# Rescheduling the normalisation stages inside the feed-forward phase, and reworking its GpSimd waits and scatter-completion signalling

A Trainium2 kernel in raw Bass, reviewed for correctness before it was run.

## The reference

~~~python
import numpy as np
import jax
import jax.numpy as jnp
def _softmax(x, axis=-1):
    return jax.nn.softmax(x, axis=axis)
def _gelu(x):
    return jax.nn.gelu(x, approximate=True)
def _silu(x):
    return jax.nn.silu(x)
def _sigmoid(x):
    return jax.nn.sigmoid(x)
def _layernorm(x, axis=-1, eps=1e-05):
    m = jnp.mean(x, axis=axis, keepdims=True)
    v = jnp.var(x, axis=axis, keepdims=True)
    return (x - m) / jnp.sqrt(v + eps)
def _scatter_add(tgt, idx, src, axis=0):
    return tgt.at[idx].add(src)
def _segment_sum(src, seg, n):
    return jax.ops.segment_sum(src, seg, n)
kernel_name = 'mk_seq_postln_d1_jaxref_r4_00a8a4'
def setup_inputs(seed: int=0):
    np.random.seed(seed)
    _w = jnp.asarray
    def _L0_attn_setup():
        import jax, jax.numpy as jnp
        import numpy as np
        import math
        D_MODEL = 1024
        NUM_HEADS = 32
        NUM_KV_HEADS = 8
        HEAD_DIM = D_MODEL // NUM_HEADS
        GROUP = NUM_HEADS // NUM_KV_HEADS
        SEQ_LEN = 512
        BATCH = 2
        ROPE_THETA = 10000.0
        def apply_rope(x, start_pos=0):
            b, h, s, hd = x.shape
            inv_freq = 1.0 / ROPE_THETA ** (jnp.arange(0, hd, 2, dtype=jnp.float32) / hd)
            pos = jnp.arange(start_pos, start_pos + s, dtype=jnp.float32)
            ang = pos[:, None] * inv_freq[None, :]
            cos = jnp.cos(ang).astype(x.dtype)
            sin = jnp.sin(ang).astype(x.dtype)
            xr = x[..., 0::2]
            xi = x[..., 1::2]
            out_r = xr * cos - xi * sin
            out_i = xr * sin + xi * cos
            return jnp.stack([out_r, out_i], axis=-1).reshape(b, h, s, hd)
        key = jax.random.key(seed)
        ks = jax.random.split(key, 5)
        qkv_dim = HEAD_DIM * (NUM_HEADS + 2 * NUM_KV_HEADS)
        scale = 1.0 / math.sqrt(D_MODEL)
        return {'x': jax.random.normal(ks[0], (BATCH, SEQ_LEN, D_MODEL), jnp.float32), 'w_qkv': jax.random.normal(ks[1], (qkv_dim, D_MODEL), jnp.float32) * scale, 'b_qkv': jax.random.normal(ks[2], (qkv_dim,), jnp.float32) * 0.01, 'w_o': jax.random.normal(ks[3], (D_MODEL, D_MODEL), jnp.float32) * scale, 'b_o': jax.random.normal(ks[4], (D_MODEL,), jnp.float32) * 0.01}
    _L0_attn_in = _L0_attn_setup()
    def _L0_ffn_setup():
        import jax, jax.numpy as jnp
        import numpy as np
        B, L, H, Dh, M = (4, 512, 16, 64, 256)
        D = H * Dh
        key = jax.random.key(seed)
        kx, ku, kd, kp = jax.random.split(key, 4)
        x = jax.random.normal(kx, (B, L, D), dtype=jnp.float32)
        up = jax.random.normal(ku, (H, Dh, M), dtype=jnp.float32)
        down = jax.random.normal(kd, (H, M, Dh), dtype=jnp.float32)
        perm = jax.random.permutation(kp, D)
        return {'x': x, 'up': up, 'down': down, 'perm': perm}
    _L0_ffn_in = _L0_ffn_setup()
    _d = {'L0_attn_x': _L0_attn_in['x'], 'L0_attn_w_qkv': _L0_attn_in['w_qkv'], 'L0_attn_b_qkv': _L0_attn_in['b_qkv'], 'L0_attn_w_o': _L0_attn_in['w_o'], 'L0_attn_b_o': _L0_attn_in['b_o'], 'L0_ffn_up': _L0_ffn_in['up'], 'L0_ffn_down': _L0_ffn_in['down'], 'L0_ffn_perm': _L0_ffn_in['perm']}
    _x0 = _d['L0_attn_x']
    _d['L0_attn_x'] = jax.random.normal(jax.random.fold_in(jax.random.key(seed), 1), (2, 2048, 1024), dtype=_x0.dtype)
    del _x0
    return _d
def reference(L0_attn_x, L0_attn_w_qkv, L0_attn_b_qkv, L0_attn_w_o, L0_attn_b_o, L0_ffn_up, L0_ffn_down, L0_ffn_perm):
    def _L0_attn_ref(x, w_qkv, b_qkv, w_o, b_o):
        import jax, jax.numpy as jnp
        import numpy as np
        import math
        D_MODEL = 1024
        NUM_HEADS = 32
        NUM_KV_HEADS = 8
        HEAD_DIM = D_MODEL // NUM_HEADS
        GROUP = NUM_HEADS // NUM_KV_HEADS
        SEQ_LEN = 512
        BATCH = 2
        ROPE_THETA = 10000.0
        def apply_rope(x, start_pos=0):
            b, h, s, hd = x.shape
            inv_freq = 1.0 / ROPE_THETA ** (jnp.arange(0, hd, 2, dtype=jnp.float32) / hd)
            pos = jnp.arange(start_pos, start_pos + s, dtype=jnp.float32)
            ang = pos[:, None] * inv_freq[None, :]
            cos = jnp.cos(ang).astype(x.dtype)
            sin = jnp.sin(ang).astype(x.dtype)
            xr = x[..., 0::2]
            xi = x[..., 1::2]
            out_r = xr * cos - xi * sin
            out_i = xr * sin + xi * cos
            return jnp.stack([out_r, out_i], axis=-1).reshape(b, h, s, hd)
        bs, seq_len, d_model = x.shape
        qkv = x @ w_qkv.T + b_qkv
        q_dim = NUM_HEADS * HEAD_DIM
        kv_dim = NUM_KV_HEADS * HEAD_DIM
        q, k, v = jnp.split(qkv, [q_dim, q_dim + kv_dim], axis=-1)
        q = q.reshape(bs, seq_len, NUM_HEADS, HEAD_DIM).transpose(0, 2, 1, 3)
        k = k.reshape(bs, seq_len, NUM_KV_HEADS, HEAD_DIM).transpose(0, 2, 1, 3)
        v = v.reshape(bs, seq_len, NUM_KV_HEADS, HEAD_DIM).transpose(0, 2, 1, 3)
        q = apply_rope(q, 0)
        k = apply_rope(k, 0)
        k = jnp.repeat(k, GROUP, axis=1)
        v = jnp.repeat(v, GROUP, axis=1)
        scores = jnp.einsum('bhqd,bhkd->bhqk', q, k) / math.sqrt(HEAD_DIM)
        causal = jnp.tril(jnp.ones((seq_len, seq_len), dtype=bool))
        scores = jnp.where(causal[None, None, :, :], scores, jnp.float32(-1e+20))
        attn = jax.nn.softmax(scores, axis=-1)
        out = jnp.einsum('bhqk,bhkd->bhqd', attn, v)
        out = out.transpose(0, 2, 1, 3).reshape(bs, seq_len, d_model)
        return out @ w_o.T + b_o
    def _L0_ffn_ref(x, up, down, perm):
        import jax, jax.numpy as jnp
        import numpy as np
        B, L, H, Dh, M = (4, 512, 16, 64, 256)
        D = H * Dh
        b, l, Dm = x.shape
        h, d = (up.shape[0], up.shape[1])
        unperm = jnp.argsort(perm)
        t = x.reshape(b * l, Dm)
        t = t[:, perm]
        t = t.reshape(b * l, h, d)
        t = jnp.einsum('bhd,hdm->bhm', t, up)
        t = jax.nn.gelu(t, approximate=False)
        t = jnp.einsum('bhm,hmd->bhd', t, down)
        t = t.reshape(b * l, h * d)
        t = t[:, unperm]
        out = t.reshape(b, l, Dm)
        return out
    x = L0_attn_x
    x = _layernorm(x + _L0_attn_ref(x, L0_attn_w_qkv, L0_attn_b_qkv, L0_attn_w_o, L0_attn_b_o), axis=-1)
    x = _layernorm(x + _L0_ffn_ref(x, L0_ffn_up, L0_ffn_down, L0_ffn_perm), axis=-1)
    return x
_drawn_inputs = setup_inputs
def setup_inputs(seed=0):
    import zlib
    import numpy as np
    out = dict(_drawn_inputs(seed))
    spreads = {}
    factors = {'L0_attn_b_qkv': 4.73, 'L0_attn_b_o': 5.895}
    for name, (base, spread) in spreads.items():
        noise = np.random.default_rng([zlib.crc32(name.encode()), seed]).standard_normal(out[name].shape)
        drawn = base * np.exp(spread * noise) if base else spread * noise
        out[name] = jnp.asarray(drawn.astype(out[name].dtype))
    for name, factor in factors.items():
        out[name] = (out[name] * factor).astype(out[name].dtype)
    return out
~~~

## The kernel before

This version deadlocked:

~~~text
DeadlockException: Deadlock detected!
simulate(): machine quiescent with 9 timeline(s) still parked — deadlock:
  core 0 I-10202: parked on DeviceAcquire { device: Engine { engine: DVE, component: WAIT_STAGE }, role: OTHER, parts: DeviceParts { mask: 65535, mode: 0 } }
  core 0 I-8332: parked on SemWait { wait: SyncWait { sync_type: semaphore, id: 165, ant_name: Some("norm_centre_2"), wait_mode: sem_ge_reg, wait_value: None, wait_reg: Some("Activation_tmp_8329") }, receive_overhead_ns: 8 }
  core 0 I-8334: parked on DeviceAcquire { device: Engine { engine: Activation, component: WAIT_STAGE }, role: OTHER, parts: DeviceParts { mask: 65535, mode: 0 } }
  core 0 I-8736: parked on SemWait { wait: SyncWait { sync_type: semaphore, id: 166, ant_name: Some("norm_squared_2"), wait_mode: sem_ge_reg, wait_value: None, wait_reg: Some("Pool_tmp_8716") }, receive_overhead_ns: 35 }
  core 0 I-8738: parked on DeviceAcquire { device: Engine { engine: Pool, component: WAIT_STAGE }, role: OTHER, parts: DeviceParts { mask: 65535, mode: 0 } }
  core 0 I-9122: parked on SemWait { wait: SyncWait { sync_type: semaphore, id: 181, ant_name: Some("down_ready"), wait_mode: sem_ge_reg, wait_value: None, wait_reg: Some("DVE_tmp_9119") }, receive_overhead_ns: 7 }
  core 0 I-9123: parked on DeviceAcquire { device: Engine { engine: DVE, component: WAIT_STAGE }, role: OTHER, parts: DeviceParts { mask: 65535, mode: 0 } }
[cut]
~~~

Parts that the change does not touch are left out, as marked.

~~~python
from contextlib import ExitStack
import concourse.bass as bass
import numpy as np
from concourse import mybir
from concourse.alu_op_type import AluOpType as ALU
F32 = mybir.dt.float32
F32R = mybir.dt.float32r
I32 = mybir.dt.int32
U32 = mybir.dt.uint32
ACT = mybir.ActivationFunctionType
AX = mybir.AxisListType
P = 128
B, S, D = 2, 2048, 1024
T = B * S
H, KV, HD = 32, 8, 32
HALF = HD // 2
CH = 512
NCH = T // CH
CPB = S // CH
KT = D // P
NKV = KV * HD
QK_PAIRS = (H + KV) * HALF // P
HPT = P // HALF
EPS = 1e-5
LOWEST = -3.0e38
FH, FD, FM = 16, 64, 256
DMA = 16
def ds(start, size):
    return bass.ds(start, size)
def project(nc, xT, wqkvT, bias_qk, bias_v, cos, sin, qk_halves, v_keys):
    with ExitStack() as ctx:
        def sb(name, shape, dt):
            return ctx.enter_context(nc.sbuf_tensor(name, shape, dt))
        def sem(name):
            return ctx.enter_context(nc.semaphore(name))
        NW = 2 * QK_PAIRS * P + NKV
        w_hi = sb("w_hi", [P, KT, NW], F32R)
        w_lo = sb("w_lo", [P, KT, NW], F32R)
        x_in = sb("x_in", [P, KT, CH], F32)
        w_in = x_in[:, 0:6, :].rearrange("p a c -> p (a c)").rearrange("p (s n) -> p s n", s=2)
        x_hi = sb("x_hi", [P, 2, KT, CH], F32R)
        x_lo = sb("x_lo", [P, 2, KT, CH], F32R)
        trig = sb("trig", [P, 2, CH], F32)
        prod = sb("prod", [P, 4, CH], F32)
        rot = prod[:, 0:2, :]
        halves = sb("halves", [P, 4, CH], F32R)
        v_out = sb("v_out", [P, 2, NKV], F32)
        bqk = sb("bqk", [P, 2 * QK_PAIRS], F32)
        bv = sb("bv", [P, NKV], F32)
        ps_qk = ctx.enter_context(nc.psum_tensor("ps_qk", [P, 2, 2, CH], F32))
        ps_v = ctx.enter_context(nc.psum_tensor("ps_v", [P, 2, CH], F32))
        bias_in = sem("bias_in")
        w_loaded = [sem(f"w_loaded{i}") for i in range(2)]
        w_hi_done = sem("w_hi_done")
        w_split = sem("w_split")
        x_loaded = sem("x_loaded")
        x_hi_done = sem("x_hi_done")
        x_split = sem("x_split")
# ... lines 59 to 69 left out
        ITER = NCH // 2
        @block.sync
        def _(sp):
            sp.dma_start(bqk[:, :], bias_qk).then_inc(bias_in, DMA)
            sp.dma_start(bv[:, :], bias_v.rearrange("(a n) -> a n", a=1).to_broadcast([P, NKV])).then_inc(bias_in, DMA)
            for k in range(KT):
                if k >= 2:
                    sp.wait_ge(w_split, k - 1)
                sp.dma_start(w_in[:, k % 2, :], wqkvT[k * P:(k + 1) * P, :]).then_inc(w_loaded[k % 2], DMA)
            sp.sem_inc(qk_stored, 4 * DMA)
            for i in range(2):
                sp.sem_inc(v_stored[i], DMA)
            sp.wait_ge(x_split, 1)
            sp.dma_start(x_in[:, :, :], xT[:, 0:CH].rearrange("(k p) t -> p k t", p=P)).then_inc(x_loaded, DMA)
            with sp.Fori(0, ITER) as it:
                for u in range(2):
# ... lines 86 to 90 left out
                    sp.wait_ge(x_split, c + 2)
                    sp.dma_start(x_in[:, :, :], xT[:, ds(((c + 1) % NCH) * CH, CH)]
                                 .rearrange("(k p) t -> p k t", p=P)).then_inc(x_loaded, DMA)
                    for j in range(QK_PAIRS):
# ... lines 95 to 99 left out
                    for t in range(CH // P):
                        sp.wait_ge(v_added, c * 4 + t + 5)
                        sp.dma_start(v_keys[ds(c // CPB, 1), :, :, ds((c % CPB) * 4 + t, 1), :]
                                     .rearrange("b g p k d -> p (b g) (k d)"),
                                     v_out[:, t % 2, :].rearrange("p (g d) -> p g d", d=HD)).then_inc(v_stored[t % 2], DMA)
            sp.wait_ge(qk_stored, 4 * DMA * (NCH * QK_PAIRS + 1))
            for i in range(2):
                sp.wait_ge(v_stored[i], DMA * (NCH * 2 + 1))
            sp.wait_ge(x_loaded, DMA * (NCH + 1))
        @block.scalar
        def _(act):
# ... lines 111 to 130 left out
        def _(pool):
            pool.sem_inc(rope_lo, 1)
            with pool.Fori(0, ITER) as it:
                for u in range(2):
# ... lines 135 to 142 left out
        def _(dve):
            dve.sem_inc(rope_mul, 2)
            dve.sem_inc(v_added, 4)
            for k in range(KT):
                dve.wait_ge(w_hi_done, k + 1)
                ins = dve.tensor_tensor(w_lo[:, k, :], w_in[:, k % 2, :], w_hi[:, k, :].bitcast(F32), ALU.subtract)
                ins.then_inc(w_split, 1)
            dve.wait_ge(w_split, KT)
            dve.sem_inc(x_split, 1)
            dve.wait_ge(bias_in, 2 * DMA)
            def split_x(c, u):
# ... lines 154 to 181 left out
        def _(pe):
            pe.sem_inc(v_ready, 2)
            pe.wait_ge(w_split, KT)
            with pe.Fori(0, ITER) as it:
# ... lines 186 to 209 left out
QT = S // P
SLOTS = 2
NPAIR = B * H // 2
STEPS = [(c, kt) for c in range(CPB) for kt in range((c + 1) * CH // P)]
NSTEP = len(STEPS)
CHUNK_END = [STEPS.index((c, (c + 1) * CH // P - 1)) + 1 for c in range(CPB)]
UNITS = [(j, t, g) for t in range(QT) for g in range(t * P // CH + 1) for j in range(2)]
NUNIT = len(UNITS) + 2
ROWS = 3 * HD
RING = 4
FIRST_UNIT, PER_STEP, TRANSPOSE_AT = 4, 3, 34
def unit_slots():
    slots, n = [[] for _ in STEPS], 0
    for i in range(FIRST_UNIT, NSTEP):
        while n < len(UNITS) and len(slots[i]) < PER_STEP:
            slots[i].append(n)
            n += 1
    assert n == len(UNITS) and max(i for i, x in enumerate(slots) if x) < TRANSPOSE_AT - 1
    slots[TRANSPOSE_AT] += [n, n + 1]
    return slots
def attend(nc, qk_halves, v_keys, identity, att_o, att_l):
    with ExitStack() as ctx:
        def sb(name, shape, dt):
            return ctx.enter_context(nc.sbuf_tensor(name, shape, dt))
        def sem(name):
            return ctx.enter_context(nc.semaphore(name))
# ... lines 236 to 247 left out
        ps_s = ctx.enter_context(nc.psum_tensor("ps_s", [P, 2, 2, CH], F32))
        ps_o = ctx.enter_context(nc.psum_tensor("ps_o", [P, 2, CH], F32))
        ps_m = ctx.enter_context(nc.psum_tensor("ps_m", [P, 2, CH], F32))
# ... lines 251 to 255 left out
        s_ready = sem("s_ready")
        exp_done = sem("exp_done")
        masked = sem("masked")
        pv_done = sem("pv_done")
        o_copied = sem("o_copied")
        o_stored = [sem(f"o_stored{i}") for i in range(2)]
        m_ready = sem("m_ready")
        m_used = sem("m_used")
        max_step = sem("max_step")
        rows_loaded = sem("rows_loaded")
        dve_passed = sem("dve_passed")
        pool_passed = sem("pool_passed")
        block = ctx.enter_context(nc.Block())
        slots_of_units = unit_slots()
        NDIAG = CPB * (CH // P)
        def stages(eng, stage):
            with eng.Fori(0, NPAIR // 2 - 1) as it:
                for s in range(SLOTS):
                    stage(it, s, True)
# ... lines 275 to 277 left out
        def _(sp):
# ... lines 279 to 292 left out
            def load_rows(it, s, p):
                sp.wait_ge(m_used, (p + 1) * NUNIT + 2)
                for j in range(2):
                    for half in range(2):
# ... lines 297 to 306 left out
            for i in range(2):
                sp.sem_inc(o_stored[i], 4 * DMA)
            load_kv(0, 0)
            for c in range(CPB):
# ... lines 311 to 314 left out
            def stage(it, s, more):
# ... lines 316 to 319 left out
                if more:
                    sp.wait_ge(pv_done, p * NSTEP + RING)
                    load_kv(*nxt)
                    load_q(*nxt, CPB - 1)
                for c in range(CPB):
                    if more and c == CPB - 1:
                        load_rows(*nxt, p + 1)
                    if c < CPB - 1 and not last:
                        sp.wait_ge(s_ready, p * NSTEP + CHUNK_END[c])
                        load_q(*after, c)
                    store_o(it, s, p, c)
            stages(sp, stage)
            for i in range(2):
                sp.wait_ge(o_stored[i], 4 * DMA * (NPAIR * CPB // 2 + 1))
        @block.scalar
        def _(act):
            act.sem_inc(exp_done, 2)
            act.sem_inc(o_copied, 2)
            def copy_o(p, c):
                act.wait_ge(pv_done, p * NSTEP + CHUNK_END[c] + RING)
                act.wait_ge(o_stored[c % 2], (p * 2 + c // 2 + 1) * 4 * DMA)
                act.activation(o_sb[:, c % 2, :], ps_o[:, c % 2, :], ACT.Copy).then_inc(o_copied, 1)
            def stage(it, s, more):
                p = it * 2 + s
                for n, (c, kt) in enumerate(STEPS):
                    off = max(kt * P - c * CH, 0)
                    act.wait_ge(s_ready, p * NSTEP + n + 1)
                    act.wait_ge(pv_done, p * NSTEP + n + 1)
                    act.activation(probs[:, n % RING, :, off:CH], ps_s[:, n % 2, :, off:CH], ACT.Exp,
                                   scale=HD ** -0.5).then_inc(exp_done, 1)
                    if c and kt == 0:
                        copy_o(p, c - 1)
                copy_o(p, CPB - 1)
            stages(act, stage)
        @block.gpsimd
        def _(pool):
            def stage(it, s, more):
                p = it * 2 + s
                for n, (c, kt) in enumerate(STEPS):
                    off = kt * P - c * CH
                    if off >= 0:
                        pool.wait_ge(exp_done, p * NSTEP + n + 3)
                        pool.sem_inc(pool_passed, 1)
                        diagonal = probs[:, n % RING, :, off:off + P]
                        pool.affine_select(out=diagonal, in_=diagonal, compare_op=ALU.is_ge, fill=0.0, base=0,
                                           pattern=[[0, 2], [1, P]], channel_multiplier=-1).then_inc(masked, 1)
            pool.memset(causal[:, :], 0.0).then_inc(causal_ready, 1)
            pool.wait_ge(causal_ready, 1)
            pool.affine_select(out=causal[:, CH - P:CH], in_=causal[:, CH - P:CH], compare_op=ALU.is_ge, fill=LOWEST,
                               base=0, pattern=[[-1, P]], channel_multiplier=1).then_inc(causal_ready, 1)
            stages(pool, stage)
        @block.vector
        def _(dve):
            dve.sem_inc(m_used, 2)
            dve.memset(part_max[:, :, :, :], LOWEST)
            dve.memset(k_st[ROWS:ROWS + 2, :, :].bitcast(F32), 1.0)
            dve.memset(v_st[:, :, :, HD:2 * HD], 1.0).then_inc(ones_ready, 1)
            dve.wait_ge(ones_ready, 1)
            dve.wait_ge(causal_ready, 2)
            def unit(p, n):
                if n < len(UNITS):
                    j, t, g = UNITS[n]
                    w = min(CH, (t + 1) * P - g * CH)
                    dve.wait_ge(m_ready, p * NUNIT + n + 1)
                    if g == t * P // CH:
                        dve.sem_inc(dve_passed, 1)
                        dve.tensor_tensor_reduce(scratch[:, n % 2, 0:w], ps_m[:, n % 2, 0:w], causal[:, CH - w:CH], 1.0, LOWEST,
                                                 ALU.add, ALU.max, part_max[:, j, t, g:g + 1]).then_inc(m_used, 1)
                    else:
                        dve.tensor_reduce(part_max[:, j, t, g:g + 1], ps_m[:, n % 2, 0:w], AX.X, ALU.max).then_inc(m_used, 1)
                else:
                    dve.wait_ge(m_ready, p * NUNIT + n + 1)
                    dve.tensor_copy(max_rows[:, n % 2, :], ps_m[0:2 * QT, n % 2, 0:P]).then_inc(m_used, 1)
            def finish(p):
                dve.wait_ge(m_used, p * NUNIT + len(UNITS) + 2)
                dve.tensor_reduce(neg_max[:, :, :], part_max[:, :, :, :], AX.X, ALU.max, negate=True).then_inc(max_step, 1)
                dve.wait_ge(max_step, p * 3 + 1)
                dve.tensor_copy(max_halves[:, :, 0, :], neg_max[:, :, :]).then_inc(max_step, 1)
                dve.wait_ge(max_step, p * 3 + 2)
                dve.tensor_tensor(max_halves[:, :, 1, :], neg_max[:, :, :], max_halves[:, :, 0, :].bitcast(F32),
                                  ALU.subtract).then_inc(max_step, 1)
            for n in range(NUNIT):
                if n == len(UNITS):
                    finish(0)
                unit(0, n)
            def stage(it, s, more):
                p = it * 2 + s
                if more:
                    for units in slots_of_units:
                        for n in units:
                            if n == len(UNITS):
                                finish(p + 1)
                            unit(p + 1, n)
            stages(dve, stage)
        @block.tensor
        def _(pe):
            def unit(p, s, n):
                pe.wait_ge(m_used, p * NUNIT + n + 1)
                if n < len(UNITS):
                    j, t, g = UNITS[n]
                    w = min(CH, (t + 1) * P - g * CH)
                    pe.matmul(ps_m[:, n % 2, 0:w], q_st[0:ROWS, s, j, t * P:(t + 1) * P],
                              k_st[0:ROWS, s, g * CH:g * CH + w], start=True, stop=True).then_inc(m_ready, 1)
                else:
                    j = n - len(UNITS)
                    pe.wait_ge(max_step, p * 3 + 3)
                    pe.transpose(ps_m[0:2 * QT, n % 2, 0:P], max_halves[:, j, :, :].bitcast(F32), ident[:, :]).then_inc(m_ready, 1)
            def loads(it, s, c):
                pe.wait_ge(kv_loaded[s], (it * 3 + 3) * DMA)
                pe.wait_ge(q_loaded[s], (it + 1) * 4 * CPB * DMA)
            pe.sem_inc(pv_done, RING)
            pe.wait_ge(ident_in, DMA)
            pe.wait_ge(ones_ready, 1)
            loads(0, 0, 0)
            for n in range(NUNIT):
                unit(0, 0, n)
            def stage(it, s, more):
                p = it * 2 + s
                pe.wait_ge(rows_loaded, (p + 1) * 4 * DMA)
                def pv(n):
                    c, kt = STEPS[n]
                    off = max(kt * P - c * CH, 0)
                    if kt == 0:
                        pe.wait_ge(o_copied, p * CPB + c + 1)
                    pe.wait_ge(exp_done, p * NSTEP + n + 3)
                    if kt * P >= c * CH:
                        pe.wait_ge(masked, p * NDIAG + sum(b * P >= a * CH for a, b in STEPS[:n + 1]))
# ... lines 447 to 451 left out
                for n, (c, kt) in enumerate(STEPS):
                    off = max(kt * P - c * CH, 0)
                    pe.wait_ge(exp_done, p * NSTEP + n + 1)
                    for j in range(2):
                        ins = pe.matmul(ps_s[:, n % 2, j, off:CH], k_st[0:ROWS + 2, s, kt * P:(kt + 1) * P],
# ... lines 457 to 463 left out
                    if n:
                        pv(n - 1)
                pv(NSTEP - 1)
            stages(pe, stage)
class Norm:
    def __init__(self, nc, ctx, ones, number):
        def sem(name):
            return ctx.enter_context(nc.semaphore(f"{name}_{number}"))
        self.ones = ones
        self.work = ctx.enter_context(nc.sbuf_tensor(f"norm_work_{number}", [P, KT, CH], F32))
        self.mean = ctx.enter_context(nc.sbuf_tensor(f"norm_mean_{number}", [P, CH], F32))
        self.root = ctx.enter_context(nc.sbuf_tensor(f"norm_root_{number}", [P, CH], F32))
        self.eps = ctx.enter_context(nc.sbuf_tensor(f"norm_eps_{number}", [P, 1], F32))
        self.psum = ctx.enter_context(nc.psum_tensor(f"norm_psum_{number}", [P, 2, CH], F32))
# ... lines 478 to 483 left out
        self.scaled = sem("norm_scaled")
    def pool_sum(self, pool, n, src, first):
        w = self.work
        pool.tensor_tensor(w[:, 0:4, :], src[:, 0:4, :], src[:, 4:8, :], ALU.add).then_inc(self.tree, 1)
        pool.wait_ge(self.tree, n * 6 + first + 1)
        pool.tensor_tensor(w[:, 0:2, :], w[:, 0:2, :], w[:, 2:4, :], ALU.add).then_inc(self.tree, 1)
        pool.wait_ge(self.tree, n * 6 + first + 2)
        pool.tensor_tensor(w[:, 0, :], w[:, 0, :], w[:, 1, :], ALU.add).then_inc(self.tree, 1)
    def pool(self, pool, n, z):
# ... lines 493 to 512 left out
    def dve_scale(self, dve, n, z):
# ... lines 514 to 516 left out
        dve.tensor_tensor(z, z, self.root[:, :].unsqueeze(1).to_broadcast([P, KT, CH]), ALU.mult).then_inc(self.scaled, 1)
def chunks(eng, chunk):
    chunk(0, 0, True, False)
    with eng.Fori(0, (NCH - 2) // 2) as it:
        for u in range(2):
            chunk(it * 2 + u + 1, (u + 1) % 2, False, False)
    chunk(NCH - 1, (NCH - 1) % 2, False, True)
def mix(nc, xT, att_o, att_l, woT, bias_o, x1):
    with ExitStack() as ctx:
        def sb(name, shape, dt):
            return ctx.enter_context(nc.sbuf_tensor(name, shape, dt))
        def sem(name):
            return ctx.enter_context(nc.semaphore(name))
# ... lines 530 to 538 left out
        ps = ctx.enter_context(nc.psum_tensor("ps3", [P, 4, CH], F32))
# ... lines 540 to 552 left out
        tile_used = sem("tile_used3")
        stored = [sem(f"stored3_{i}") for i in range(2)]
        block = ctx.enter_context(nc.Block())
        def token(c):
            return (c // CPB, (c % CPB) * CH)
        @block.sync
        def _(sp):
# ... lines 560 to 565 left out
            def store(c, slot):
                sp.wait_ge(norm.scaled, c * 2 + 3)
                sp.dma_start(x1[ds(c, 1)].rearrange("c (k p) t -> p (c k) t", p=P), z[:, slot, :, :]).then_inc(stored[slot], DMA)
            sp.dma_start(bo[:, :], bias_o).then_inc(bias_in, DMA)
            for k in range(KT):
# ... lines 571 to 576 left out
            for i in range(2):
                sp.sem_inc(stored[i], DMA)
            load_att(0)
            load_x(0, 0)
            def chunk(c, slot, first, last):
                if not last:
                    sp.wait_ge(a_split, c + 2)
                    load_att(c + 1)
                if not first:
                    store(c - 1, 1 - slot)
                if not last:
                    if not first:
                        sp.wait_ge(stored[1 - slot], ((c - 1) // 2 + 2) * DMA)
                    load_x(c + 1, 1 - slot)
            chunks(sp, chunk)
            store(NCH - 1, (NCH - 1) % 2)
            for i in range(2):
                sp.wait_ge(stored[i], (NCH // 2 + 1) * DMA)
        @block.scalar
        def _(act):
            for k in range(KT):
                act.wait_ge(w_loaded[k % 2], (k // 2 + 1) * DMA)
                act.activation(w_hi[:, k, :], w_in[:, k % 4, :], ACT.Copy).then_inc(w_hi_done, 1)
            def chunk(c, slot, first, last):
                act.wait_ge(divided, c * 2 + 2)
                act.wait_ge(tile_ready, c * KT + 1)
                act.activation(a_hi[:, :, :], att[:, :, :], ACT.Copy).then_inc(a_hi_done, 1)
                if not first:
                    norm.act_square(act, c - 1, z[:, 1 - slot, :, :])
                    norm.act_root(act, c - 1)
            chunks(act, chunk)
            norm.act_square(act, NCH - 1, z[:, (NCH - 1) % 2, :, :])
            norm.act_root(act, NCH - 1)
        @block.gpsimd
        def _(pool):
            pool.memset(ones[:, :], 1.0).then_inc(const_ready, 1)
            pool.memset(norm.eps[:, :], EPS).then_inc(const_ready, 1)
            pool.wait_ge(w_split, KT)
            def chunk(c, slot, first, last):
                if not first:
                    norm.pool(pool, c - 1, z[:, 1 - slot, :, :])
            chunks(pool, chunk)
            norm.pool(pool, NCH - 1, z[:, (NCH - 1) % 2, :, :])
        @block.vector
        def _(dve):
            dve.sem_inc(tile_used, 4)
            dve.sem_inc(a_split, 1)
            dve.sem_inc(norm.scaled, 1)
            for k in range(KT):
                dve.wait_ge(w_hi_done, k + 1)
# ... lines 627 to 633 left out
            divide(0)
            def chunk(c, slot, first, last):
                dve.wait_ge(a_hi_done, c + 1)
                dve.tensor_tensor(a_lo[:, :, :], att[:, :, :], a_hi[:, :, :].bitcast(F32), ALU.subtract).then_inc(a_split, 1)
                dve.wait_ge(x_loaded[slot], (c // 2 + 1) * DMA)
                for m in range(KT):
# ... lines 640 to 642 left out
                    ins.then_inc(tile_used, 1)
                    if m == 2 and not first:
                        norm.dve_centre(dve, c - 1, z[:, 1 - slot, :, :])
                    if m == 4 and not last:
                        divide(c + 1)
                    if m == 6 and not first:
                        norm.dve_scale(dve, c - 1, z[:, 1 - slot, :, :])
                dve.wait_ge(tile_used, (c + 1) * KT + 4)
                dve.sem_inc(norm.z_ready, 1)
            chunks(dve, chunk)
            norm.dve_centre(dve, NCH - 1, z[:, (NCH - 1) % 2, :, :])
            norm.dve_scale(dve, NCH - 1, z[:, (NCH - 1) % 2, :, :])
        @block.tensor
        def _(pe):
            pe.sem_inc(tile_ready, 1)
            pe.sem_inc(norm.summed, 1)
            pe.wait_ge(const_ready, 2)
            pe.wait_ge(w_split, KT)
            def chunk(c, slot, first, last):
                pe.wait_ge(a_split, c + 2)
                for m in range(KT):
# ... lines 664 to 668 left out
                    ins.then_inc(tile_ready, 1)
                    if m == 2 and not first:
                        norm.pe(pe, c - 1, 0)
                    if m == 5 and not first:
                        norm.pe(pe, c - 1, 1)
            chunks(pe, chunk)
            norm.pe(pe, NCH - 1, 0)
            norm.pe(pe, NCH - 1, 1)
def feed(nc, x1, perm, up, down, out):
    with ExitStack() as ctx:
        def sb(name, shape, dt):
            return ctx.enter_context(nc.sbuf_tensor(name, shape, dt))
        def sem(name):
            return ctx.enter_context(nc.semaphore(name))
        MT = FM // P
        t_in = sb("t_in", [P, FH, CH], F32)
        t_st = sb("t_st", [P, FH, CH], F32R)
        up_hi = sb("up_hi", [P, FH, FM], F32R)
        up_lo = sb("up_lo", [P, FH, FM], F32R)
        w_dn = sb("w_dn", [P, FH, MT, FD], F32)
        act_out = sb("act_out", [P, 4, MT, CH], F32)
        z = sb("z4", [P, 2, KT, CH], F32)
        index = sb("index", [P, FH + KT], I32)
        gather_rows = sb("gather_rows", [P, FH], I32)
        scatter_rows = sb("scatter_rows", [P, KT], I32)
        ones = sb("ones4", [P, P], F32)
        ps_u = ctx.enter_context(nc.psum_tensor("ps_u", [P, 2, MT, CH], F32))
        ps_d = ctx.enter_context(nc.psum_tensor("ps_d", [P, 2, CH], F32))
        norm = Norm(nc, ctx, ones[:, :], 2)
        up_in = t_in[:, 0:FH // 2, :].rearrange("p h c -> p (h c)").rearrange("p (h m) -> p h m", h=FH)
        const_ready = sem("const_ready4")
        index_in = sem("index_in")
        w_loaded = sem("w_loaded4")
        up_hi_done = sem("up_hi_done")
        up_split = sem("up_split")
        rows_ready = sem("rows_ready")
        scatter_ready = sem("scatter_ready")
        gathered = sem("gathered")
        t_hi_done = sem("t_hi_done")
        t_split = sem("t_split")
        up_ready = sem("up_ready")
        gelu_done = sem("gelu_done")
        down_ready = sem("down_ready")
        z_added = sem("z_added")
        stored = [sem(f"stored4_{i}") for i in range(2)]
        block = ctx.enter_context(nc.Block())
        x1_rows = x1.rearrange("c d t -> (c d) t")
        out_rows = out.rearrange("c d t -> (c d) t")
        NP2 = FH // 2
        @block.sync
        def _(sp):
            sp.dma_start(index[:, :], perm).then_inc(index_in, DMA)
            for half in range(2):
                sp.dma_start(up_in[half * FD:(half + 1) * FD], up.rearrange("h d m -> d h m")).then_inc(w_loaded, DMA)
            sp.dma_start(w_dn[:, :, :, :], down.rearrange("h (m p) d -> p h m d", p=P)).then_inc(w_loaded, DMA)
        @block.scalar
        def _(act):
            act.sem_inc(gelu_done, 2)
            act.wait_ge(w_loaded, 3 * DMA)
            act.activation(up_hi[:, :, :], up_in, ACT.Copy).then_inc(up_hi_done, 1)
            def chunk(c, slot, first, last):
                act.wait_ge(gathered, (c + 1) * FH * DMA)
                act.wait_ge(up_ready, c * FH + 1)
                act.activation(t_st[:, :, :], t_in[:, :, :], ACT.Copy).then_inc(t_hi_done, 1)
                for h in range(FH):
                    act.wait_ge(up_ready, c * FH + h + 2)
                    act.wait_ge(down_ready, c * NP2 + h // 2 + 1)
                    act.activation(act_out[:, h % 4, :, :], ps_u[:, h % 2, :, :], ACT.Gelu).then_inc(gelu_done, 1)
                    if h == 4 and not first:
                        norm.act_square(act, c - 1, z[:, 1 - slot, :, :])
                    if h == 10 and not first:
                        norm.act_root(act, c - 1)
            chunks(act, chunk)
            norm.act_square(act, NCH - 1, z[:, (NCH - 1) % 2, :, :])
            norm.act_root(act, NCH - 1)
        @block.gpsimd
        def _(pool):
            pool.memset(ones[:, :], 1.0).then_inc(const_ready, 1)
            pool.memset(norm.eps[:, :], EPS).then_inc(const_ready, 1)
            for i in range(2):
                pool.sem_inc(stored[i], KT * DMA)
            pool.wait_ge(index_in, DMA)
            pool.tensor_copy(gather_rows[:, :], index[:, 0:FH]).then_inc(rows_ready, 1)
            pool.tensor_copy(scatter_rows[:, :], index[:, FH:FH + KT]).then_inc(scatter_ready, 1)
            pool.wait_ge(up_split, 1)
            def gather(c):
                pool.wait_ge(rows_ready, c + 1)
                for h in range(FH):
                    pool.indirect_dma_start(t_in[:, h, :], None, x1_rows,
                                            bass.IndirectOffsetOnAxis(ap=gather_rows[:, h:h + 1].bitcast(U32), axis=0)).then_inc(gathered, DMA)
            def scatter(c, slot):
                pool.wait_ge(norm.scaled, c * 2 + 3)
                pool.wait_ge(scatter_ready, c + 1)
                for k in range(KT):
                    pool.indirect_dma_start(out_rows, bass.IndirectOffsetOnAxis(ap=scatter_rows[:, k:k + 1].bitcast(U32), axis=0),
                                            z[:, slot, k, :], None).then_inc(stored[slot], DMA)
            def next_rows(rows, done):
                pool.tensor_scalar(rows, rows, float(D), None, ALU.add).then_inc(done, 1)
            gather(0)
            def chunk(c, slot, first, last):
                if not last:
                    pool.wait_ge(gathered, (c + 1) * FH * DMA)
                    next_rows(gather_rows[:, :], rows_ready)
                if not first:
                    norm.pool(pool, c - 1, z[:, 1 - slot, :, :])
                if not last:
                    pool.wait_ge(z_added, (c + 1) * NP2 + 2)
                    gather(c + 1)
                if not first:
                    scatter(c - 1, 1 - slot)
                    pool.wait_ge(stored[1 - slot], ((c - 1) // 2 + 2) * KT * DMA)
                    next_rows(scatter_rows[:, :], scatter_ready)
            chunks(pool, chunk)
            norm.pool(pool, NCH - 1, z[:, (NCH - 1) % 2, :, :])
            scatter(NCH - 1, (NCH - 1) % 2)
            for i in range(2):
                pool.wait_ge(stored[i], (NCH // 2 + 1) * KT * DMA)
        @block.vector
        def _(dve):
            dve.sem_inc(z_added, 2)
            dve.sem_inc(norm.scaled, 1)
            dve.wait_ge(up_hi_done, 1)
            dve.tensor_tensor(up_lo[:, :, :], up_in, up_hi[:, :, :].bitcast(F32), ALU.subtract).then_inc(up_split, 1)
            def chunk(c, slot, first, last):
                dve.wait_ge(t_hi_done, c + 1)
                low = t_st[FD:P, :, :]
                dve.tensor_tensor(low, t_in[FD:P, :, :], low.bitcast(F32), ALU.subtract).then_inc(t_split, 1)
                dve.wait_ge(stored[slot], (c // 2 + 1) * KT * DMA)
                for i in range(NP2):
                    dve.wait_ge(down_ready, c * NP2 + i + 3)
                    for half in range(2):
                        rows = slice(half * FD, (half + 1) * FD)
                        ins = dve.tensor_tensor(z[rows, slot, i, :], ps_d[rows, i % 2, :], t_in[rows, 2 * i + half, :], ALU.add)
                    ins.then_inc(z_added, 1)
                    if i == 2 and not first:
                        norm.dve_centre(dve, c - 1, z[:, 1 - slot, :, :])
                    if i == 6 and not first:
                        norm.dve_scale(dve, c - 1, z[:, 1 - slot, :, :])
                dve.wait_ge(z_added, (c + 1) * NP2 + 2)
                dve.sem_inc(norm.z_ready, 1)
            chunks(dve, chunk)
            norm.dve_centre(dve, NCH - 1, z[:, (NCH - 1) % 2, :, :])
            norm.dve_scale(dve, NCH - 1, z[:, (NCH - 1) % 2, :, :])
        @block.tensor
        def _(pe):
            pe.sem_inc(up_ready, 1)
            pe.sem_inc(down_ready, 2)
            pe.sem_inc(norm.summed, 1)
            pe.wait_ge(const_ready, 2)
            pe.wait_ge(w_loaded, 3 * DMA)
            pe.wait_ge(up_split, 1)
            def chunk(c, slot, first, last):
                pe.wait_ge(t_split, c + 1)
                def down_pair(i):
                    pe.wait_ge(gelu_done, c * FH + 2 * i + 4)
                    pe.wait_ge(z_added, c * NP2 + i + 1)
                    for m in range(MT):
                        for half in range(2):
                            h = 2 * i + half
                            ins = pe.matmul(ps_d[half * FD:(half + 1) * FD, i % 2, :], w_dn[:, h, m, :], act_out[:, h % 4, m, :],
                                            start=(m == 0), stop=(m == MT - 1), skip_group_check=True)
                    ins.then_inc(down_ready, 1)
                for h in range(FH):
                    pe.wait_ge(gelu_done, c * FH + h + 1)
                    for m in range(MT):
                        for i, w in enumerate((up_hi, up_lo)):
                            ins = pe.matmul(ps_u[:, h % 2, m, :], w[:, h, m * P:(m + 1) * P], t_st[:, h, :], start=(i == 0), stop=(i == 1))
                    ins.then_inc(up_ready, 1)
                    if h % 2 == 0 and h:
                        down_pair(h // 2 - 1)
                    if h == 3 and not first:
                        norm.pe(pe, c - 1, 0)
                    if h == 9 and not first:
                        norm.pe(pe, c - 1, 1)
                down_pair(NP2 - 1)
            chunks(pe, chunk)
            norm.pe(pe, NCH - 1, 0)
            norm.pe(pe, NCH - 1, 1)
def build(nc, arrays, phases=4):
    def given(name):
        a = arrays[name]
        return nc.dram_tensor(name, a.shape, mybir.dt.from_np(a.dtype), kind="ExternalInput").ap()
    def kept(name, shape):
        return nc.dram_tensor(name, shape, F32, kind="Internal").ap()
    g = {name: given(name) for name in arrays}
    out = nc.dram_tensor("out_0_dram", [NCH, D, CH], F32, kind="ExternalOutput").ap()
    qk_halves = kept("qk_halves", [B, H + KV, 4, HALF, S])
    v_keys = kept("v_keys", [B, KV, P, S // P, HD])
    att_o = kept("att_o", [B, H, HD, S])
    att_l = kept("att_l", [B, H, HD, S])
    x1 = kept("x1", [NCH, D, CH])
    project(nc, g["xT"], g["wqkvT"], g["bias_qk"], g["bias_v"], g["cos"], g["sin"], qk_halves, v_keys)
    if phases >= 2:
        attend(nc, qk_halves, v_keys, g["identity"], att_o, att_l)
    if phases >= 3:
        mix(nc, g["xT"], att_o, att_l, g["woT"], g["bias_o"], x1)
    if phases >= 4:
        feed(nc, x1, g["perm"], g["up"], g["down"], out)
def host_layout(L0_attn_x, L0_attn_w_qkv, L0_attn_b_qkv, L0_attn_w_o, L0_attn_b_o, L0_ffn_up, L0_ffn_down, L0_ffn_perm):
    c = np.ascontiguousarray
    rows = np.arange((H + KV) * HD).reshape(QK_PAIRS, HPT, HALF, 2).transpose(0, 3, 1, 2).reshape(-1)
# ... lines 870 to 873 left out
    return {
# ... lines 875 to 882 left out
        "perm": c(np.concatenate([np.tile(perm.reshape(FH, FD).T, (2, 1)), perm.reshape(KT, P).T], axis=1)),
        "cos": c(np.tile(np.cos(angle.astype(np.float64)).astype(np.float32), (HPT, 1))),
        "sin": c(np.tile(np.sin(angle.astype(np.float64)).astype(np.float32), (HPT, 1))),
# ... lines 886 to 898 left out
~~~

## The change

The feed-forward phase overlaps the layer norm of chunk c-1 with the up, GELU and down work of chunk c. The change moves the square, root, centre and second-sum stages to loop positions where the work they depend on has already been issued. It adds a helper, `wait_apart`, that places a wait on its own `sem_inc` ahead of indirect DMAs and other GpSimd operations. It also replaces the vector engine's direct wait on the scatter DMA semaphores with a `scattered` counter, which GpSimd raises once the scatter has landed.

~~~diff
--- before.py
+++ after.py
@@ -26,8 +26,11 @@
 FH, FD, FM = 16, 64, 256
 DMA = 16
 def ds(start, size):
     return bass.ds(start, size)
+def wait_apart(eng, sem, value, passed):
+    eng.wait_ge(sem, value)
+    eng.sem_inc(passed, 1)
 def project(nc, xT, wqkvT, bias_qk, bias_v, cos, sin, qk_halves, v_keys):
     with ExitStack() as ctx:
         def sb(name, shape, dt):
             return ctx.enter_context(nc.sbuf_tensor(name, shape, dt))
@@ -357,10 +360,9 @@
                 p = it * 2 + s
                 for n, (c, kt) in enumerate(STEPS):
                     off = kt * P - c * CH
                     if off >= 0:
-                        pool.wait_ge(exp_done, p * NSTEP + n + 3)
-                        pool.sem_inc(pool_passed, 1)
+                        wait_apart(pool, exp_done, p * NSTEP + n + 3, pool_passed)
                         diagonal = probs[:, n % RING, :, off:off + P]
                         pool.affine_select(out=diagonal, in_=diagonal, compare_op=ALU.is_ge, fill=0.0, base=0,
                                            pattern=[[0, 2], [1, P]], channel_multiplier=-1).then_inc(masked, 1)
             pool.memset(causal[:, :], 0.0).then_inc(causal_ready, 1)
@@ -379,14 +381,14 @@
             def unit(p, n):
                 if n < len(UNITS):
                     j, t, g = UNITS[n]
                     w = min(CH, (t + 1) * P - g * CH)
-                    dve.wait_ge(m_ready, p * NUNIT + n + 1)
                     if g == t * P // CH:
-                        dve.sem_inc(dve_passed, 1)
+                        wait_apart(dve, m_ready, p * NUNIT + n + 1, dve_passed)
                         dve.tensor_tensor_reduce(scratch[:, n % 2, 0:w], ps_m[:, n % 2, 0:w], causal[:, CH - w:CH], 1.0, LOWEST,
                                                  ALU.add, ALU.max, part_max[:, j, t, g:g + 1]).then_inc(m_used, 1)
                     else:
+                        dve.wait_ge(m_ready, p * NUNIT + n + 1)
                         dve.tensor_reduce(part_max[:, j, t, g:g + 1], ps_m[:, n % 2, 0:w], AX.X, ALU.max).then_inc(m_used, 1)
                 else:
                     dve.wait_ge(m_ready, p * NUNIT + n + 1)
                     dve.tensor_copy(max_rows[:, n % 2, :], ps_m[0:2 * QT, n % 2, 0:P]).then_inc(m_used, 1)
@@ -710,8 +712,10 @@
         gelu_done = sem("gelu_done")
         down_ready = sem("down_ready")
         z_added = sem("z_added")
         stored = [sem(f"stored4_{i}") for i in range(2)]
+        scattered = sem("scattered")
+        passed = sem("passed4")
         block = ctx.enter_context(nc.Block())
         x1_rows = x1.rearrange("c d t -> (c d) t")
         out_rows = out.rearrange("c d t -> (c d) t")
         NP2 = FH // 2
@@ -733,57 +737,56 @@
                 for h in range(FH):
                     act.wait_ge(up_ready, c * FH + h + 2)
                     act.wait_ge(down_ready, c * NP2 + h // 2 + 1)
                     act.activation(act_out[:, h % 4, :, :], ps_u[:, h % 2, :, :], ACT.Gelu).then_inc(gelu_done, 1)
-                    if h == 4 and not first:
+                    if h == 7 and not first:
                         norm.act_square(act, c - 1, z[:, 1 - slot, :, :])
-                    if h == 10 and not first:
+                    if h == 13 and not first:
                         norm.act_root(act, c - 1)
             chunks(act, chunk)
             norm.act_square(act, NCH - 1, z[:, (NCH - 1) % 2, :, :])
             norm.act_root(act, NCH - 1)
         @block.gpsimd
         def _(pool):
             pool.memset(ones[:, :], 1.0).then_inc(const_ready, 1)
             pool.memset(norm.eps[:, :], EPS).then_inc(const_ready, 1)
-            for i in range(2):
-                pool.sem_inc(stored[i], KT * DMA)
+            pool.sem_inc(scattered, 2)
             pool.wait_ge(index_in, DMA)
             pool.tensor_copy(gather_rows[:, :], index[:, 0:FH]).then_inc(rows_ready, 1)
             pool.tensor_copy(scatter_rows[:, :], index[:, FH:FH + KT]).then_inc(scatter_ready, 1)
             pool.wait_ge(up_split, 1)
             def gather(c):
-                pool.wait_ge(rows_ready, c + 1)
+                wait_apart(pool, rows_ready, c + 1, passed)
                 for h in range(FH):
                     pool.indirect_dma_start(t_in[:, h, :], None, x1_rows,
                                             bass.IndirectOffsetOnAxis(ap=gather_rows[:, h:h + 1].bitcast(U32), axis=0)).then_inc(gathered, DMA)
             def scatter(c, slot):
                 pool.wait_ge(norm.scaled, c * 2 + 3)
-                pool.wait_ge(scatter_ready, c + 1)
+                wait_apart(pool, scatter_ready, c + 1, passed)
                 for k in range(KT):
                     pool.indirect_dma_start(out_rows, bass.IndirectOffsetOnAxis(ap=scatter_rows[:, k:k + 1].bitcast(U32), axis=0),
                                             z[:, slot, k, :], None).then_inc(stored[slot], DMA)
             def next_rows(rows, done):
                 pool.tensor_scalar(rows, rows, float(D), None, ALU.add).then_inc(done, 1)
             gather(0)
             def chunk(c, slot, first, last):
                 if not last:
-                    pool.wait_ge(gathered, (c + 1) * FH * DMA)
+                    wait_apart(pool, gathered, (c + 1) * FH * DMA, passed)
                     next_rows(gather_rows[:, :], rows_ready)
                 if not first:
                     norm.pool(pool, c - 1, z[:, 1 - slot, :, :])
                 if not last:
-                    pool.wait_ge(z_added, (c + 1) * NP2 + 2)
+                    wait_apart(pool, z_added, (c + 1) * NP2 + 2, passed)
                     gather(c + 1)
                 if not first:
                     scatter(c - 1, 1 - slot)
-                    pool.wait_ge(stored[1 - slot], ((c - 1) // 2 + 2) * KT * DMA)
+                    wait_apart(pool, stored[1 - slot], ((c - 1) // 2 + 1) * KT * DMA, scattered)
                     next_rows(scatter_rows[:, :], scatter_ready)
             chunks(pool, chunk)
             norm.pool(pool, NCH - 1, z[:, (NCH - 1) % 2, :, :])
             scatter(NCH - 1, (NCH - 1) % 2)
             for i in range(2):
-                pool.wait_ge(stored[i], (NCH // 2 + 1) * KT * DMA)
+                pool.wait_ge(stored[i], NCH // 2 * KT * DMA)
         @block.vector
         def _(dve):
             dve.sem_inc(z_added, 2)
             dve.sem_inc(norm.scaled, 1)
@@ -792,16 +795,16 @@
             def chunk(c, slot, first, last):
                 dve.wait_ge(t_hi_done, c + 1)
                 low = t_st[FD:P, :, :]
                 dve.tensor_tensor(low, t_in[FD:P, :, :], low.bitcast(F32), ALU.subtract).then_inc(t_split, 1)
-                dve.wait_ge(stored[slot], (c // 2 + 1) * KT * DMA)
+                dve.wait_ge(scattered, c + 1)
                 for i in range(NP2):
                     dve.wait_ge(down_ready, c * NP2 + i + 3)
                     for half in range(2):
                         rows = slice(half * FD, (half + 1) * FD)
                         ins = dve.tensor_tensor(z[rows, slot, i, :], ps_d[rows, i % 2, :], t_in[rows, 2 * i + half, :], ALU.add)
                     ins.then_inc(z_added, 1)
-                    if i == 2 and not first:
+                    if i == 1 and not first:
                         norm.dve_centre(dve, c - 1, z[:, 1 - slot, :, :])
                     if i == 6 and not first:
                         norm.dve_scale(dve, c - 1, z[:, 1 - slot, :, :])
                 dve.wait_ge(z_added, (c + 1) * NP2 + 2)
@@ -837,9 +840,9 @@
                     if h % 2 == 0 and h:
                         down_pair(h // 2 - 1)
                     if h == 3 and not first:
                         norm.pe(pe, c - 1, 0)
-                    if h == 9 and not first:
+                    if h == 12 and not first:
                         norm.pe(pe, c - 1, 1)
                 down_pair(NP2 - 1)
             chunks(pe, chunk)
             norm.pe(pe, NCH - 1, 0)
~~~

## The check

The check is the build for the chip, then a run in the instruction-level simulator with its race detector on. The run must end, and the outputs must be finite and agree with the reference within bounds. The ways it can end:

A. it passes
B. a data race: two accesses to the same memory (SBUF, PSUM or DRAM) that nothing orders, a PSUM bank conflict among them
C. a semaphore race: a wait that different increments can meet, or an increment or clear that is not ordered with a wait and can change what the wait sees
D. deadlock or hang: instructions wait on each other for ever, whether the build finds the cycle, the simulator stops, or the run times out
E. NaN or inf turns up in an output or on the way
F. wrong values: finite, but they differ from the reference by more than the check allows
G. a read of memory that was never written or still holds another tile's data, or an access out of bounds
H. the build refuses the kernel: no space, an operand or instruction that the hardware rules do not allow, or a check of the builder such as low-precision accumulation
I. the chip stops the program with an error

## The review, before the run

**The old cycle.** ACT stopped after GELU 4 in `act_square`, waiting for the centre. DVE centred only after add 2. Add 2 needed `down_pair(2)`, which needs `gelu_done` at c*16+8. With the initial 2, that is GELUs 0..5. GELU 5 stood behind the square, so nothing could move.

**New schedule, chunk c > 0.**
- PE runs `norm.pe(.., 0)` at h=3. It needs only the first GpSimd tree sum, which hangs on the `z_ready` given at the end of chunk c-1.
- `down_pair(1)` follows at h=4. Up(4) needs GELUs 0..2, and the pair needs `gelu_done` c*16+6, which is GELUs 0..3. `z_added` c*8+2 is already met.
- DVE centres after add 1. ACT squares after GELU 7, whose own wait, `down_ready` c*8+4, is pair 1. The centre depends on no GELU later than 3.
- GpSimd forms the second sum. PE takes it at h=12, after `down_pair(5)`, which needs GELUs 0..11. ACT has passed the square by then.
- By their own `down_ready` waits, GELUs 8..11 need at most pair 3, and that pair needs GELUs 0..7 and adds 0..1.
- Up(13) needs GELUs 0..11. GELU 13 needs pair 4. ACT then takes the root, whose sum PE issued before up(13).
- DVE scales after add 6. That add needs `down_pair(6)`, hence GELUs 0..13, all issued before the root. No cycle remains.

**`scattered`.** It starts at 2, and GpSimd chunk k ≥ 1 adds one, so it reads 2+k after chunk k. DVE chunk c waits for c+1, which means GpSimd chunk c-1 has seen `scatter(c-2)` land. That is the previous user of `z[:, slot]`. GpSimd's tail of chunk c-1 needs only chunk c-1's adds and scale, so this wait closes no loop.

**`stored`.** The initial increment is gone, and both waits shrink to match. After `scatter(c-1)` a slot holds ((c-1)//2+1)*128. At the end each slot holds 4*128 = 512, which equals `NCH // 2 * KT * DMA`. Only DMAs raise it, and each batch of eight is fully awaited before that slot's next batch.

**Row tables.** `rows_ready` is c+2 when `gather(c+1)` waits for c+2. `scatter_ready` is c when `scatter(c-1)` waits for c, and 8 at the last scatter. Each `next_rows` runs after its DMAs have completed. The indices stay below 8192, so the fp32 add is exact.

**Reuse of `t_in`.** `gather(c+1)` waits for `z_added` (c+1)*8+2, which is every add of chunk c. ACT's copy precedes those adds through `t_hi_done`, and DVE's subtraction through `t_split` and `down_ready`. `gathered` is fully awaited before the next batch.

**Other buffers.** `act_out` has four slots guarded by `down_ready`, `ps_u` two guarded by `gelu_done`, and `ps_d` two guarded by `z_added`. The moved calls keep their order on every engine, so the guards inside `Norm` mean what they did. PSUM use is 4+2+2 = 8 banks.

**Attention.** `wait_apart` emits the same wait and `sem_inc` in the same order as before. Nothing waits on the `passed` counters.

**Down matmuls.** The two halves interleave in one bank with `start=(m == 0)`. The Trainium skill's PSUM page says a first matmul clears bits per bank and 32-partition quadrant. Rows 0..63 and 64..127 are therefore independent.

**Layout.** The scatter sends row i*128+p to `perm[i*128+p]`, which is the inverse of `unperm`. The norm does not depend on feature order, and every output row is written once.

**Least trusted place.** In the shown schedule the old run stopped before `scatter(0)`, so the eight unordered indirect writes into `out_rows` appear never to have been simulated. Their rows are disjoint because `perm` is a permutation. A detector that took the whole tensor as each write's range would object. The hidden bodies of `Norm` and the end-to-end accuracy are the other unknowns; an identical `Norm` ran to completion in `mix`.

A 72%, B 9%, C 3%, D 5%, E 1%, F 6%, G 1%, H 2%, I 1%.

Forecast: A.

## The result

The version passed the check.

## Why

**The cycle that stopped the earlier version.** In code order, ACT ran GELUs 0 to 4, then `act_square`, then GELU 5. DVE ran adds 0 to 2, then `dve_centre`. PE issued `down_pair(2)` after up(6).

The square waited for the centre, and the tool shows ACT parked on `norm_centre_2`. The centre stood behind add 2, whose wait `c * NP2 + i + 3` is c\*8+5. After the initial 2, that means pairs 0 to 2; the tool shows DVE parked on `down_ready`. Pair 2 waits for c\*16+8, which is GELUs 0 to 5, and GELU 5 stood behind the square. The PE link is counted from code, because the tool text is cut. GpSimd, parked on `norm_squared_2`, was a consequence.

**The new order.** `if i == 1 and not first:` puts the centre behind pair 1, which waits for c\*16+6, or GELUs 0 to 3. `if h == 7 and not first:` puts the square behind GELU 7. Everything the centre needs is therefore ahead of the square on ACT. By the printed waits, either move alone would open that cycle; neither was run alone.

**The second sum and the root.** Moving the sum to h=12 meant that the root had to move too. At h=12, PE runs `down_pair(5)` before `norm.pe(pe, c - 1, 1)`, and that pair waits for c\*16+14, which is GELUs 0 to 11. Suppose the root had stayed after GELU 10. GELU 11 would stand behind the root, and the root would wait for a sum that PE issues only after a pair needing GELU 11. That would deadlock, provided `act_root` waits for the second sum; its body is left out, and the variant was not run. With the root after GELU 13, the pair is free to go. Add 6 then needs pair 6, hence GELUs 0 to 13, all ahead of the root, so `dve_scale` can follow add 6.

**`scattered`.** `pool.sem_inc(scattered, 2)` starts it at 2, and GpSimd chunks 1 to 7 add one each. `dve.wait_ge(scattered, c + 1)` asks for 1, 2, 3 up to 8. For chunk 2 the value 3 means scatter(0) has landed, so `z` slot 0 is free.

A start of 1 would hang. DVE chunk 1 would wait for 2, which GpSimd raises after scatter(0). Scatter(0) waits for `norm.scaled`, raised later in that same DVE chunk. A start of 3 would let chunk 2 overwrite slot 0 while scatter(0) may still be reading it. Neither was run.

**`stored`.** The initial 128 was removed, and each GpSimd wait on it fell by 128. Chunk 1 waits for 128 on slot 0 and chunk 7 for 512. At the end both slots hold four batches of 128, equal to `NCH // 2 * KT * DMA`. Removing the start value while keeping GpSimd's old waits would hang on the first batch, at 256 against 128.

**The indirect DMAs.** The eight scatters of a chunk are not ordered among themselves, but `perm` is a permutation, so their rows are disjoint. The passing run shows that the detector accepts them. `gather(c + 1)` stands behind `wait_apart(pool, z_added, (c + 1) * NP2 + 2, passed)`, after the last add that reads `t_in`.

**What is not settled.** No run of the new schedule leaves `wait_apart` out, so nothing shows whether the `sem_inc` instructions added on `passed4` matter for the check. In the printed lines no wait reads `passed4`, and the two attention uses emit what stood there before. Most of the bodies inside `Norm` are left out. The margin by which the outputs agree with the reference is not given.

## On a chip

Nothing shown ran on a chip. The Trainium skill's page "ScalarE: Activation LUTs" says functions there are piecewise cubics with a per-function error, so the accuracy of `ACT.Gelu` against the exact GELU of the reference remains to be measured on hardware.

## The review in hindsight

The forecast was right. The deciding step was to turn each wait into the list of GELUs, pairs and adds it needs, and then to check that none of them stood behind the waiter: "`down_pair(1)` follows at h=4" for the centre, and "That add needs `down_pair(6)`, hence GELUs 0..13, all issued before the root" for the scale. It also carried the same counts through the old version, where they agree with the parked waits in the tool text.

The place it trusted least, the unordered writes into `out_rows`, was the right one to doubt: the old schedule could not have reached a scatter. It gave the code reason for safety, disjoint rows from a permutation, and the pass confirmed that the detector accepts them.

One small gap remains. Each pair of DVE adds puts its increment only on the second instruction, through `ins.then_inc(z_added, 1)`, and the review used that count for `ps_d` and `t_in` without saying why it also covers the first add. The printed code and the passing run give no sign of trouble there.

## What to carry to other kernels

When one stage is interleaved into another's loop, convert each wait at the insertion point into the trips it needs, subtract the initial increments, and check that none of those trips stands later on an engine the wait blocks. Moving one half of a hand-off calls for the same count on its partner, because a later producer may first have to pass a wait that the consumer now holds back. When a semaphore's initial increment is removed, check every wait on it, the final drain included, against the new totals.
